# A change to a kernel

A Trainium2 kernel in raw Bass. Each change is traced through the code before it is run; then its result is given, and at the end why.

## The inputs

From the reference program:

~~~python
kernel_name = 'mk_adj_preln_d1_adj_256_38f256'
_drawn_inputs = setup_inputs
def setup_inputs(seed: int = 0):
    np.random.seed(seed)
    _w = jnp.asarray
    def _rec_inputs():
        import jax
        import jax.numpy as jnp
        _gk = jax.random.key(seed)
        x = -0.0005207 + 1.001 * jax.random.normal(jax.random.fold_in(_gk, 1), (8192, 256), jnp.float32)
        _w = (1.0 + jnp.arange(8192, dtype=jnp.float32)) ** -0.5
        _w = _w / _w.mean()
        _pij = jnp.clip(0.000488281 * _w[:, None] * _w[None, :], 0.0, 1.0)
        _a = jax.random.uniform(jax.random.fold_in(_gk, 2), (8192, 8192)) < _pij
        _a = jnp.logical_or(_a, jnp.eye(8192, dtype=bool))
        _af = _a.astype(jnp.float32)
        adj = _af
        return x, adj
    x, adj = _rec_inputs()
    def _L0_gnn_setup():
        import jax, jax.numpy as jnp
        import numpy as np
        N = 8192
        F = 256
        NEG_INF = -9000000000000000.0
        ALPHA = 0.2
        THRESH = 1e-06
        key = jax.random.key(seed)
        k1, k2, k3, k4 = jax.random.split(key, 4)
        x = jax.random.normal(k1, (N, F), jnp.float32)
        h0 = jax.random.normal(k2, (N, F), jnp.float32)
        limit = float(np.sqrt(6.0 / (2 * F + 1)) * 1.414)
        a = jax.random.uniform(k3, (2 * F, 1), jnp.float32, -limit, limit)
        temp = jnp.zeros((5,), jnp.float32)
        adj = jax.random.bernoulli(k4, 0.005, (N, N)).astype(jnp.float32)
        adj = jnp.maximum(adj, jnp.eye(N, dtype=jnp.float32))
        return {'x': x, 'h0': h0, 'a': a, 'temp': temp, 'adj': adj, 'l': 1}
    _L0_gnn_all = _L0_gnn_setup()
    _L0_gnn_in = {k: v for k, v in _L0_gnn_all.items() if k in ('h0', 'a', 'temp', )}
    del _L0_gnn_all
    return {
        "x": x,
        "adj": adj,
        "L0_gnn_h0": _L0_gnn_in["h0"],
        "L0_gnn_a": _L0_gnn_in["a"],
        "L0_gnn_temp": _L0_gnn_in["temp"],
    }
def setup_inputs(seed=0):
    import zlib
    import numpy as np
    out = dict(_drawn_inputs(seed))
    spreads = {'L0_gnn_temp': (0.0, 0.8)}
    factors = {}
    for name, (base, spread) in spreads.items():
        noise = np.random.default_rng([zlib.crc32(name.encode()), seed]).standard_normal(out[name].shape)
        drawn = base * np.exp(spread * noise) if base else spread * noise
        out[name] = jnp.asarray(drawn.astype(out[name].dtype))
    for name, factor in factors.items():
        out[name] = (out[name] * factor).astype(out[name].dtype)
    return out
~~~

## The kernel

This version passes the check below. Parts that the changes do not touch are left out, as marked.

~~~python
import concourse.bass as bass
from concourse import mybir
from contextlib import ExitStack
fp32 = mybir.dt.float32
i32 = mybir.dt.int32
bf16 = mybir.dt.bfloat16
ALU = mybir.AluOpType
ACT = mybir.ActivationFunctionType
AX = mybir.AxisListType
def adj_preln_kernel(nc, x, adj, h0, a, temp, out):
    N, F = x.shape
    P = 128
    NT = N // P
    AUG = F + 8
    COL_F2, COL_F1 = F, F + 1
    GT = 8
    HALF = N // 2
    NG = NT // GT
    CW = 1024
    CB = CW // P
    CP = N // CW // 2
# ... lines 22 to 28 left out
    NB = N // FW
    EMPTY = float(-2 ** (NB + 8))
    J0 = float(127 * FW - 1)
    OUT = float(2 * N)
    DENSE = 1000.0
    NEG = 9.0e15
    ALPHA = 0.2
# ... lines 36 to 38 left out
    with ctx:
        def sb(name, shape, dt=fp32):
            return ctx.enter_context(nc.sbuf_tensor(name, shape, dt))
        def pb(name, shape, dt=fp32):
            return ctx.enter_context(nc.psum_tensor(name, shape, dt))
        def sem(name):
            return ctx.enter_context(nc.semaphore(name))
        haug_d = nc.dram_tensor("haug_d", (N, AUG), fp32).ap()
        feat_d = nc.dram_tensor("feat_d", (N, F), fp32).ap()
        f2_d = nc.dram_tensor("f2_d", (NT, P), fp32).ap()
        dense_d = nc.dram_tensor("dense_d", (N, F), fp32).ap()
        pt_d = nc.dram_tensor("pt_d", (NT, P, N), fp32).ap()
        ident = sb("ident", [P, P])
        zeros = sb("zeros", [P, P])
        a_row = sb("a_row", [P, 2 * F])
# ... lines 54 to 57 left out
        F1 = sb("F1", [P, NT])
# ... lines 59 to 81 left out
        R = sb("R", [P, 6 * CW + 2 * CB * AUG + AUG])
        W2 = sb("W2", [P, 2, N])
        X = R[:, 0:2 * GT * F].rearrange("p (u b f) -> p u b f", u=2, b=GT)
        HO = 2 * GT * F
        H = R[:, HO:HO + 2 * GT * AUG].rearrange("p (u b f) -> p u b f", u=2, b=GT)
        SC = R[:, 0:2 * CW].rearrange("p (u c) -> p u c", u=2)
        PC = R[:, 2 * CW:4 * CW].rearrange("p (u c) -> p u c", u=2)
        PT = R[:, 4 * CW:6 * CW].rearrange("p (u c) -> p u c", u=2)
        HB = R[:, 6 * CW:6 * CW + 2 * CB * AUG].rearrange("p (u b f) -> p u b f", u=2, b=CB)
        FB = R[:, 6 * CW:6 * CW + 2 * CB * F].rearrange("p (u b f) -> p u b f", u=2, b=CB)
        EO = 6 * CW + 2 * CB * AUG
        HT = R[:, EO:EO + AUG]
        A = W2[:, 0, :]
        F2B = W2[:, 1, :]
        KS1, KC = KR + 1, KR + 2
        G = R[:, 0:2 * KS1 * AUG].rearrange("p (u k f) -> p u k f", u=2, k=KS1)
        KF = KS1 * F
        W2F = W2[:].rearrange("p u n -> p (u n)")
        RINGS = [(R[:] if v < 2 else W2F)[:, (v % 2) * KF:(v % 2 + 1) * KF].rearrange("p (k f) -> p k f", k=KS1) for v in range(RING)]
        XR, H0R, FR, OR = (W2F[:, 2 * KF + i * RING * F:2 * KF + (i + 1) * RING * F].rearrange("p (v f) -> p v f", v=RING) for i in range(4))
        RWR = W2F[:, 2 * KF + 4 * RING * F:2 * KF + 4 * RING * F + RING * P].rearrange("p (v e) -> p v e", v=RING)
        TR = W2F[:, 2 * KF + 4 * RING * F + RING * P:2 * KF + 4 * RING * F + RING * P + 2 * F].rearrange("p (u f) -> p u f", u=2)
        SG = sb("SG", [P, 2, N], bf16)
# ... lines 105 to 111 left out
        ABOVE = sb("ABOVE", [P, 1])
        DEG = sb("DEG", [P, 2, 2])
# ... lines 114 to 147 left out
        IDS = sb("IDS", [P, 2, KR], i32)
        HTS = sb("HTS", [P, 2, AUG])
        FTS = sb("FTS", [P, 2, F])
        XHO = sb("XHO", [P, 3, 2, F])
        XTS, H0S, OTS = (XHO[:, i] for i in range(3))
        KB = XHO[:, 0:2].rearrange("p a b f -> p a (b f)")
        COLS = XHO[:, 2].rearrange("p a f -> p (a f)")[:, 0:FW // 2].bitcast(bf16)
        VAL = sb("VAL", [P, K])
        TOP = sb("TOP", [P, K])
        SCR = sb("SCR", [P, 2, K + 1])
        WS = sb("WS", [P, 2, K + 1])
        WQ = sb("WQ", [P, K + 1])
        cnt = sb("cnt", [P, 16])
        msm = sb("msm", [P, 2, 10])
        ksm = sb("ksm", [1, 8])
        back = sb("back", [1, NT])
        ONE_R = sb("ONE_R", [1, NT])
        lkey = sb("lkey", [1, 3, NT])
        st = sb("st", [P, GT, 6])
        mv = sb("mv", [P, 5, GT])
        sm = sb("sm", [P, 2, 6, GT])
        jnk = DG[:].rearrange("p u k e -> p (u k e)").rearrange("p (b f) -> p b f", f=F)
# ... lines 170 to 175 stand in the diff
        TP = [pb(f"TP{u}", [P, CW]) for u in range(2)]
        ACCS = [pb(f"ACC{u}", [P, 2 * F])[:, 0:F] for u in range(2)]
        ACC = ACCS[0]
        MISC = pb("MISC", [P, 4 * P])
        MOV = pb("MOV", [P, 4 * P])
        SUMS, SPR = TP[0][:, FW:FW + 2 * KC], TP[1][:, FW:FW + K + 2]
        SPW = MISC[:, 0:K]
        KP = [TP[u][:, 0:FW] for u in range(2)]
        class Steps:
            def __init__(self, eng, s, base, per):
                self.eng, self.s, self.base, self.per, self.k = eng, s, base, per, 0
            def mark(self, ins):
                self.k += 1
                ins.then_inc(self.s, 1)
            def need(self):
                self.eng.wait_ge(self.s, self.base + self.k)
            def __call__(self, ins):
                self.mark(ins)
                self.need()
            def end(self):
                assert self.k == self.per, self.k
        consts_loaded = sem("consts_loaded")
        ident_made = sem("ident_made")
        exp_made = sem("exp_made")
        x_loaded = [sem(f"x_loaded{u}") for u in range(2)]
        x_free = [sem(f"x_free{u}") for u in range(2)]
        var_ready = sem("var_ready")
        sqrt_made = sem("sqrt_made")
        norm_ready = sem("norm_ready")
        h_made = sem("h_made")
        h_done = [sem(f"h_done{u}") for u in range(2)]
        h_stored = [sem(f"h_stored{u}") for u in range(2)]
        h_free = [sem(f"h_free{u}") for u in range(2)]
        pads_set = sem("pads_set")
        prep_step = sem("prep_step")
        self_step = sem("self_step")
        f2_turned = sem("f2_turned")
        f2_copied = sem("f2_copied")
        f2_stored = sem("f2_stored")
        adj_loaded = [[sem(f"adj_loaded{u}{h}") for h in range(2)] for u in range(2)]
        diag_loaded = sem("diag_loaded")
# ... lines 217 to 222 stand in the diff
        keys_taken = [sem(f"keys_taken{u}") for u in range(2)]
        def half(h):
            return slice(h * HALF, (h + 1) * HALF)
        def at_least(eng, s, v):
            if not (isinstance(v, int) and v <= 0):
                eng.wait_ge(s, v)
        def load_adj(sp, t, u, h):
            sp.dma_start(W2[:, u, half(h)], adj[t * P:(t + 1) * P, half(h)]).then_inc(adj_loaded[u][h], 16)
        def signs(act, t, q, u, h):
            act.wait_ge(adj_loaded[u][h], 16 * q + 16)
            nc.scalar.activation(SG[:, u, half(h)], W2[:, u, half(h)], ACT.Sign, scale=2.0 ** 100,
                                 bias=ABOVE[:], accum_out=DEG[:, u, h:h + 1]).then_inc(sg_ready[u][h], 1)
            if h == 0:
                nc.scalar.mul(SDG[:, u], ident[:], DROP[:, bass.ds(t, 1)]).then_inc(self_ready, 1)
        def fold(pe, t, q, u, b0, b1):
            if b0 == 0:
                at_least(pe, keys_taken[u], q)
                nc.tensor.matmul(KP[u], FOLD[:, 0], COLS[:], start=True, stop=False)
            for b in range(b0, b1):
                if b % (NB // 2) == 0:
                    pe.wait_ge(sg_ready[u][b // (NB // 2)], q + 1)
                nc.tensor.matmul(KP[u], FOLD[:, b], SG[:, u, b * FW:(b + 1) * FW], start=False, stop=False)
# ... lines 245 to 249 left out
        haug_g = haug_d.rearrange("(g b p) f -> g p b f", b=GT, p=P)
        with nc.Block() as block:
            @block.sync
            def _(sp):
                sp.dma_start(SELF[:], adj.rearrange("a b -> (a b)")[0:N * N:N + 1].rearrange("(t p) -> p t", p=P), allow_slow_non_contiguous=True).then_inc(diag_loaded, 16)
                sp.dma_start(a_row[:], a.rearrange("f one -> one f").broadcast_to([P, 2 * F])).then_inc(consts_loaded, 16)
                sp.dma_start(temp_b[:], temp.rearrange("(one k) -> one k", one=1).broadcast_to([P, 5])).then_inc(consts_loaded, 16)
                for g in range(NG):
                    sp.wait_ge(x_free[g % 2], g // 2 + 1)
                    sp.dma_start(X[:, g % 2], x_g[g]).then_inc(x_loaded[g % 2], 16)
# ... lines 260 to 262 left out
                for u in range(2):
                    for h in range(2):
                        sp.wait_ge(sg_ready[u][h], 1)
                        load_adj(sp, 2 + u, u, h)
            @block.gpsimd
            def _(pool):
                nc.gpsimd.memset(zeros[:], 0.0)
                nc.gpsimd.memset(H[:, :, :, F + 2:AUG], 0.0).then_inc(pads_set, 1)
                nc.gpsimd.memset(R[:, HO + 2 * GT * AUG:], 0.0)
                nc.gpsimd.memset(ONES_K[:], 1.0)
                nc.gpsimd.memset(ABOVE[:], -2.0 ** -27)
# ... lines 274 to 287 left out
                nc.gpsimd.iota(OFFS[:].rearrange("one (g s) -> one g s", s=FW // P), pattern=[[0, NT * P // FW], [-P, FW // P]], base=FW - P, channel_multiplier=0).then_inc(tri_set, 1)
                pool.wait_ge(tri_set, 1)
                nc.gpsimd.memset(NEGD[:, 0:1], 2.0 ** 20)
                nc.gpsimd.affine_select(out=TRI[:], in_=TRI[:], compare_op=ALU.is_gt, fill=0.0, base=0,
                                        pattern=[[1, P]], channel_multiplier=-1)
                nc.gpsimd.iota(back[:], pattern=[[-1, NT]], base=NT, channel_multiplier=0, allow_small_or_imprecise_dtypes=True)
                nc.gpsimd.memset(ident[:], 0.0).then_inc(ident_made, 1)
                pool.wait_ge(ident_made, 1)
                nc.gpsimd.affine_select(out=ident[:], in_=ident[:], compare_op=ALU.not_equal, fill=1.0, base=0,
                                        pattern=[[-1, P]], channel_multiplier=1).then_inc(ident_made, 1)
                for u in range(2):
                    pool.sem_inc(h_free[u], 1)
                with pool.Fori(0, NG // 2) as q:
# ... lines 301 to 303 left out
                    for u in range(2):
                        pool.wait_ge(h_stored[u], 16 * q + 16)
                        pool.sem_inc(h_free[u], 1)
            @block.scalar
            def _(act):
                act.wait_ge(consts_loaded, 32)
                nc.scalar.activation(coe[:], temp_b[:], ACT.Exp, scale=-1.0).then_inc(exp_made, 1)
                for u in range(2):
                    act.sem_inc(x_free[u], 1)
                for g in range(NG):
# ... lines 314 to 318 left out
                    for b in range(GT):
                        ins = nc.scalar.activation(H[:, u, b, 0:F], X[:, u, b], ACT.Relu,
                                                   bias=sm[:, u, 5, b:b + 1], scale=sm[:, u, 4, b:b + 1])
                    ins.then_inc(h_made, 1)
                    act.drain().then_inc(x_free[u], 1)
# ... lines 324 to 336 left out
            def _(dve):
                step = Steps(dve, prep_step, 0, 4 + 9 * NG)
                def stats(g):
                    u = g % 2
                    dve.wait_ge(x_loaded[u], 16 * (g // 2) + 16)
                    for b in range(GT):
                        ins = nc.vector.bn_stats(st[:, b, :], X[:, u, b])
                    step(ins)
# ... lines 345 to 348 left out
                    step(nc.vector.tensor_scalar(mv[:, 4], mv[:, 2], 1.0 / F, EPS, ALU.mult, ALU.add))
# ... lines 350 to 361 left out
                def dots(g, b0, b1):
# ... lines 363 to 365 left out
                    for b in range(b0, b1):
                        for k, (col, w) in enumerate(((COL_F1, a_row[:, 0:F]), (COL_F2, a_row[:, F:2 * F]))):
                            ins = nc.vector.scalar_tensor_tensor(jnk[:, 2 * b + k], H[:, u, b, 0:F], 1.0, w, ALU.mult, ALU.mult,
                                                                 accum_out=H[:, u, b, col:col + 1])
                    if b1 == GT:
                        step(ins)
                        nc.vector.tensor_copy(F1[:, g * GT:(g + 1) * GT], H[:, u, :, COL_F1])
# ... lines 373 to 376 left out
                for b in range(NB):
                    nc.vector.tensor_scalar_mul(FOLD[:, b], ident[:], float(2 ** (b + 8)))
                nc.vector.tensor_scalar_mul(COLS[:], KB[:, 0], 2.0 ** -8)
                nc.vector.tensor_scalar_mul(PLACE[:, FW - P:FW], ident[:], 2.0 ** 8).then_inc(fold_set, 1)
# ... lines 381 to 387 left out
                for g in range(NG):
# ... lines 389 to 394 left out
                    if g == 0:
                        own = Steps(dve, self_step, 0, 2)
                        dve.wait_ge(diag_loaded, 16)
                        own(nc.vector.tensor_scalar(SELF[:], SELF[:], 0.0, None, ALU.is_gt))
                        own(nc.vector.tensor_scalar(SELF2[:], SELF[:], 2 * NEG, -NEG, ALU.mult, ALU.add))
                        nc.vector.tensor_tensor(DROP[:], DROP[:], SELF[:], ALU.mult).then_inc(drop_set, 1)
                        own.end()
                step.end()
                dve.wait_ge(h_done[1], NG // 2)
                step = Steps(dve, self_step, 2, 3)
                step(nc.vector.tensor_tensor(SSELF[:], F1[:], F2[:], ALU.add))
                step(nc.vector.scalar_tensor_tensor(SSELF[:], SSELF[:], ALPHA, SSELF[:], ALU.mult, ALU.max))
                step(nc.vector.tensor_tensor(SSELF[:], SSELF[:], SELF2[:], ALU.min))
                nc.vector.tensor_scalar(SELF2[:], SELF[:], 2.0, float(-N), ALU.mult, ALU.add)
                step.end()
# ... lines 410 to 442 left out
        def turns(eng, body, head, stop, last, between=None):
# ... lines 444 to 447 left out
            with eng.Fori(head // 2, stop // 2) as q:
# ... lines 449 to 454 left out
        def slots_of(eng, t):
            return eng.value_load(CTL[0:1, bass.ds(t, 1), 0:1].rearrange("a b c -> a (b c)"), min_val=1, max_val=KS1)
        def arrival_of(eng, t):
            return eng.value_load(CTL[0:1, bass.ds(t, 1), 1:2].rearrange("a b c -> a (b c)"), min_val=16, max_val=16 * KS1 * NT)
        def gather_slots(pool, t, g, ids, table, w, arrived):
            slots = slots_of(pool, t)
            def one(k):
                with pool.If(slots > k + 1):
                    pool.indirect_dma_start(out=g[:, k, 0:w], out_offset=None, in_=table,
                                            in_offset=bass.IndirectOffsetOnAxis(ap=ids[:, k:k + 1], axis=0),
                                            bounds_check=N - 1, oob_is_err=False).then_inc(arrived, 16)
            def some(k):
                for i in range(k, k + KG):
                    one(i)
# ... lines 469 to 472 left out
        def gather_tail(pool, g, idt, table, w, arrived):
            pool.indirect_dma_start(out=g[:, KR, 0:w], out_offset=None, in_=table,
                                    in_offset=bass.IndirectOffsetOnAxis(ap=idt, axis=0),
                                    bounds_check=N - 1, oob_is_err=False).then_inc(arrived, 16)
        def first_slots(eng, slots, do):
            for k in range(KG):
                with eng.If(slots > k + 1):
                    do(k)
        def other_slots(eng, slots, do):
            def some(k):
                with eng.If(slots > k + 1):
                    for i in range(k, k + KG):
                        if i == k:
                            do(i)
                        else:
                            with eng.If(slots > i + 1):
                                do(i)
                    if k + KG < KR:
                        some(k + KG)
            some(KG)
        def diagonals(act, t, u, weights, begun, done):
            slots = slots_of(act, t)
            def one(k):
                nc.scalar.mul(DG[:, u, k], ident[:], weights[:, k:k + 1])
            first_slots(act, slots, one)
            act.drain().then_inc(begun, 1)
            other_slots(act, slots, one)
            act.drain().then_inc(done, 1)
        def first_products(pe, slots, u, g):
            nc.tensor.matmul(ACCS[u], ZB[:], COLS[:, 0:F], start=True, stop=False)
            first_slots(pe, slots, lambda k: nc.tensor.matmul(ACCS[u], DG[:, u, k], g[:, k, 0:F], start=False, stop=False))
        def other_products(pe, slots, u, g, rw, done):
            other_slots(pe, slots, lambda k: nc.tensor.matmul(ACCS[u], DG[:, u, k], g[:, k, 0:F], start=False, stop=False))
            nc.tensor.matmul(ACCS[u], rw, g[:, KR, 0:F], start=False, stop=True).then_inc(done, 1)
        with nc.Block() as block:
# ... lines 508 to 513 stand in the diff
                        sp.dma_start(HTS[:, us], haug_d[bass.ds(ts * P, P), :]).then_inc(own_h_loaded[us], 16)
                    if live(4):
                        ts, qs, us = earlier(t, q, u, 4)
                        sp.wait_ge(feat_made, ts + 1)
                        sp.dma_start(feat_d[bass.ds(ts * P, P), :], FTS[:, us]).then_inc(feat_kept[us], 16)
                    if live(-4):
                        for h in range(2):
                            sp.wait_ge(sg_ready[u][h], q + 2)
                            sp.dma_start(W2[:, u, half(h)], adj[bass.ds(t * P + 4 * P, P), half(h)]).then_inc(adj_loaded[u][h], 16)
# ... lines 523 to 529 stand in the diff
            def _(act):
                def weights(t, q, u):
                    act.wait_ge(top_ready, t + 1)
                    nc.scalar.activation(WS[:, u], SCR[:, u], ACT.Exp, bias=msm[:, u, 1:2],
                                         accum_out=msm[:, u, 2:3]).then_inc(w_made, 1)
                    act.wait_ge(w_made, t + 1)
                    nc.scalar.activation(WQ[:], WS[:, u], ACT.Square, accum_out=msm[:, u, 3:4])
                    nc.scalar.copy(SW[:, bass.ds(t, 1)], WS[:, u, K:K + 1]).then_inc(sums_ready, 1)
                    diagonals(act, t, u, WS[:, u], diag_begun, diag_ready)
                    nc.scalar.copy(WGT[:, bass.ds(t, 1)].rearrange("p a k -> p (a k)"), WS[:, u, 0:KR])
                    nc.scalar.copy(IDX[:, bass.ds(t, 1)].rearrange("p a k -> p (a k)"), IDS[:, u])
                    nc.scalar.copy(JT[:, bass.ds(t, 1)], IDT[:, u:u + 1])
                    act.wait_ge(sums_ready, t + 1)
                    nc.scalar.copy(ZQ[:, bass.ds(t, 1)].rearrange("p a k -> p (a k)"), msm[:, u, 2:4]).then_inc(lists_kept, 1)
                def body(t, q, u, live):
                    if live(-2):
                        act.wait_ge(deg_taken, t + 1)
                        signs(act, t + 2, q + 1, u, 0)
                    if live(2):
                        weights(*earlier(t, q, u, 2))
                    if live(-2):
                        signs(act, t + 2, q + 1, u, 1)
# ... lines 552 to 554 left out
                with act.Fori(NT // 2 - 2, NT // 2) as q:
# ... lines 556 to 558 left out
            def _(pool):
                def body(t, q, u, live):
                    pool.wait_ge(ctl_ready, t + 1)
                    pool.wait_ge(prod_ready, t + 1)
                    gather_slots(pool, t, G[:, u], IDS[:, u], haug_d, AUG, gathered[u])
                    pool.wait_ge(tail_ready, t + 1)
                    pool.sem_inc(tail_begun, 1)
                    gather_tail(pool, G[:, u], IDT[:, u:u + 1], haug_d, AUG, gathered[u])
                turns(pool, body, 0, NT, NT)
            @block.tensor
            def _(pe):
                def body(t, q, u, live):
                    tb, qb, ub = earlier(t, q, u, 2)
                    if live(2):
                        pe.wait_ge(parts_ready, tb + 1)
                        nc.tensor.matmul(MOV[:, 0:K], RT[:, ub], M24[:], start=True, stop=False)
                        nc.tensor.matmul(MOV[:, 0:KR], ident[:], U[:], start=False, stop=True).then_inc(moved, 1)
# ... lines 576 to 597 left out
                pe.sem_inc(prod_ready, 2)
                nc.tensor.transpose(MISC[0:NT, 0:P], F2[:], ident[:]).then_inc(f2_turned, 1)
                turns(pe, body, 2, NT - 2, NT + 2)
            @block.vector
            def _(dve):
# ... lines 603 to 605 left out
                def body(t, q, u, live):
# ... lines 607 to 609 left out
                    kk = K if isinstance(t, int) and t < HEAD else KL
                    per = 29 + 4 * (kk > 16)
                    A_ = Steps(dve, s1_step, t * 33 if kk > 16 else t * 29 + 4 * HEAD, per)
                    B_, C_ = (Steps(dve, s_, t_ * n_, n_) for s_, t_, n_ in ((s2_step, tb, 4), (s3_step, tc, 8)))
                    m, s = msm[:, ub], msm[:, uc]
                    col = bass.ds(t, 1)
                    cb, cc = bass.ds(tb, 1), bass.ds(tc, 1)
                    deg, want, empty, n, neq, base, n_all, D, pre, left, end = (cnt[:, i:i + 1] for i in range(11))
# ... lines 618 to 634 left out
                    if on_b:
                        dve.wait_ge(moved, tb + 1)
                        B_.mark(ts(scr, MOV[:, 0:K], F1[:, cb], None, ALU.add))
# ... lines 638 to 640 left out
                    if on_b:
                        B_.need()
                        B_.mark(stt(scr, scr, ALPHA, scr, ALU.mult, ALU.max))
# ... lines 644 to 655 left out
                    if on_b:
                        B_.need()
                        B_.mark(nc.vector.reduce_max(m[:, 0:1], SCR[:, ub], AX.X))
# ... lines 659 to 694 left out
                    if on_c:
                        C_.need()
                        C_.mark(stt(coef, SW[:, cc], invz, coef, ALU.mult, ALU.add))
# ... lines 698 to 702 left out
                    if on_b:
                        dve.wait_ge(w_spread, tb + 1)
                        stt(JNKW[:], IOTAK, kb, SPW, ALU.is_equal, ALU.mult, accum_out=m[:, 8:9]).then_inc(we_made, 1)
# ... lines 706 to 714 left out
                    if on_c:
                        C_.need()
                        dve.wait_ge(own_h_loaded[uc], 16 * qc + 16)
                        C_.mark(ts(T0[:], HTS[:, uc, 0:F], coef, None, ALU.mult))
# ... lines 719 to 738 left out
                    if on:
# ... lines 740 to 742 left out
                        ts(empty, deg, float(-N), DENSE, ALU.is_equal, ALU.mult)
# ... lines 744 to 746 left out
                        A_(stt(VAL[:], TOP[:], 0.0, ONES_K[:], ALU.is_gt, ALU.mult, accum_out=n))
# ... lines 748 to 753 left out
                        ts(PENM[:, u], VAL[:], 2 * NEG, -NEG, ALU.mult, ALU.add)
# ... lines 755 to 758 left out
                        A_(stt(JNKD[:], SUMS[:, 0:KS1], float(P), ONES_K[:, 0:KS1], ALU.is_gt, ALU.mult, accum_out=D))
                        A_.mark(ts(CTL[0:1, col, 0], D[0:1], 0.0, None, ALU.add))
                        A_.mark(stt(JNKP[:], IOTAE[:, 0:KC], D, SUMS[:, KC:2 * KC], ALU.is_equal, ALU.mult, accum_out=pre))
                        ts(FLG[0:1, col], SUMS[0:1, KS1:KC], float(P), None, ALU.is_gt)
                        A_.mark(ts(left, n_all, D, 0.0, ALU.subtract, ALU.max))
                        A_.need()
                        dve.sem_inc(ctl_ready, 1)
                        A_.mark(ts(AGE[:], IOTAE[:], pre, None, ALU.is_ge))
                        A_.mark(tt(end, pre, left, ALU.add))
                        A_.mark(tt(ED[:, K + 1:K + 2], pre, D, ALU.subtract))
                        A_.need()
                        stt(RE[:, u], IOTAE[:], end, AGE[:], ALU.is_lt, ALU.mult).then_inc(edges_ready, 1)
# ... lines 771 to 778 left out
                        A_(stt(JNKV[:], IOTAK, ke, SPR[:, 0:K], ALU.is_equal, ALU.mult, accum_out=VE[:]))
                        ts(IDT[:, u:u + 1], VE[:], OUT, None, ALU.add).then_inc(tail_ready, 1)
                        ts(RT[:, u], IOTA1[:], ROWE[:, col], None, ALU.is_equal)
                        A_.end()
                    if on_b:
                        B_.end()
                    if on_c:
                        C_.end()
                turns(dve, body, HEAD, NT, NT + 3, lambda: nc.vector.memset(TOPR[:, KL:K], 0.0))
                list_step = sem("list_step")
                step = Steps(dve, list_step, 0, 7 + 2 * (NT // 8) + NT // RING)
                dve.wait_ge(lists_kept, NT)
                nc.vector.reciprocal(INVZ[:], ZQ[:, :, 0])
                step(ts(lkey[:, 0], FLG[:], -1.0, 1.0, ALU.mult, ALU.add))
                step(tt(lkey[:, 0], CTL[:, :, 0], lkey[:, 0], ALU.mult))
                step(ts(CTL[:, :, 0], lkey[:, 0], 1.0, None, ALU.max))
                step(ts(lkey[:, 1], CTL[:, :, 0], 16.0, None, ALU.mult))
                step(tt(ROWS[:], ZQ[:, :, 1], INVZ[:], ALU.mult))
                nc.vector.scalar_tensor_tensor(ROWS[:], ROWS[:], 0.5, INVZ[:], ALU.mult, ALU.mult)
                for r in range(1, NT // RING):
                    step(tt(lkey[:, 1, RING * r:RING * r + RING], lkey[:, 1, RING * r:RING * r + RING],
                            lkey[:, 1, RING * (r - 1):RING * r], ALU.add))
                nc.vector.tensor_copy(ARR[:], lkey[:, 1])
                step(stt(lkey[:, 0], FLG[:], 0.0, ONE_R[:], ALU.is_gt, ALU.mult, accum_out=ksm[:, 3:4]))
                nc.vector.tensor_copy(COUNT[:], ksm[:, 3:4])
                step(tt(lkey[:, 1], lkey[:, 0], back[:], ALU.mult))
                for i in range(NT // 8):
                    a_, b_ = 1 - i % 2, i % 2
                    step(mx(lkey[:, 2, 8 * i:8 * i + 8], lkey[:, a_]))
                    step(swap(lkey[:, b_], lkey[:, 2, 8 * i:8 * i + 8], lkey[:, a_], 0.0))
# ... lines 809 to 823 stand in the diff
        pt_ready = [sem(f"pt_ready{u}") for u in range(2)]
        pt_stored = [sem(f"pt_stored{u}") for u in range(2)]
        pt_free = [sem(f"pt_free{u}") for u in range(2)]
        acc_ready = sem("acc_ready")
        acc_free = sem("acc_free")
        d_step = sem("d_step")
        feat_ready = sem("feat_ready")
        feat_stored = sem("feat_stored")
        feat_free = sem("feat_free")
        haug_c = haug_d.rearrange("(c b p) f -> c p b f", b=CB, p=P)
        feat_c = feat_d.rearrange("(c b p) f -> c p b f", b=CB, p=P)
        def rows_of(dram, d, w):
            return dram[bass.ds(d * P, P), 0:w]
        def each_dense(eng, body):
            count = eng.value_load(COUNT[0:1, 0:1], min_val=0, max_val=NT)
            with eng.If(count > 0):
                with eng.Fori(0, count) as n:
                    body(n)
            with eng.Else():
# ... lines 843 to 862 stand in the diff
                act.wait_ge(f2b_loaded, 16)
                act.sem_inc(a_free, 1)
                def body(n):
# ... lines 866 to 917 stand in the diff
                    step(nc.vector.reciprocal(dsm[:, 3:4], dsm[:, 2:3]))
                    step(nc.vector.reduce_sum(dsm[:, 4:5], Qc[:], AX.X))
                    step(nc.vector.tensor_tensor(dsm[:, 5:6], dsm[:, 4:5], dsm[:, 3:4], ALU.mult))
# ... lines 921 to 926 stand in the diff
                    dve.wait_ge(feat_ready, n + 1)
                    dve.sem_inc(acc_free, 1)
                    step.end()
                each_dense(dve, body)
            @block.gpsimd
            def _(pool):
                def body(n):
                    d = tile_of(pool, n)
# ... lines 935 to 941 stand in the diff
                            pool.wait_ge(mm_done[u], cc + 2)
                            pool.sem_inc(pt_free[u], 1)
                    pool.wait_ge(feat_ready, n + 1)
                    pool.dma_start(feat_d[bass.ds(d * P, P), :], FT).then_inc(feat_stored, 16)
                    pool.wait_ge(feat_stored, 16 * n + 16)
                    pool.sem_inc(feat_free, 1)
                each_dense(pool, body)
            @block.tensor
            def _(pe):
                for u in range(2):
                    pe.sem_inc(mm_done[u], 1)
                    pe.sem_inc(tp_done[u], 1)
# ... lines 954 to 971 stand in the diff
            step(nc.vector.scalar_tensor_tensor(s[:, 0:1], rows, coe[:, 1:2], one_c0[:, 0:1], ALU.mult, ALU.add))
            step(nc.vector.tensor_tensor(s[:, 1:2], s[:, 0:1], coe[:, 3:4], ALU.mult))
            step(nc.vector.tensor_tensor(s[:, 1:2], coe[:, 1:2], s[:, 1:2], ALU.subtract))
            step(nc.vector.tensor_tensor(s[:, 1:2], s[:, 1:2], invz, ALU.mult))
            step(nc.vector.scalar_tensor_tensor(t, fr, s[:, 0:1], xr, ALU.mult, ALU.add))
            step(nc.vector.scalar_tensor_tensor(t, h0r, one_c0[:, 1:2], t, ALU.mult, ALU.add))
            if products:
                products[2].wait_ge(products[0], products[1])
            return nc.vector.scalar_tensor_tensor(o, acc, s[:, 1:2], t, ALU.mult, ALU.add)
        SGF = SG[:].rearrange("p u w -> p (u w)").bitcast(fp32)
        PT2 = SGF[:, 0:2 * CW].rearrange("p (u c) -> p u c", u=2)
        FB2 = SGF[:, 2 * CW:2 * CW + 2 * CB * F].rearrange("p (u b f) -> p u b f", u=2, b=CB)
        XD, H0D, FD, OD = (SGF[:, 2 * CW + 2 * CB * F + i * F:2 * CW + 2 * CB * F + (i + 1) * F] for i in range(4))
        ACC2 = MOV[:, 0:F]
        p2_loaded = [sem(f"p2_loaded{u}") for u in range(2)]
        p2_used = [sem(f"p2_used{u}") for u in range(2)]
        own_loaded = sem("own_loaded")
        acc2_ready = sem("acc2_ready")
        acc2_free = sem("acc2_free")
        e_step = sem("e_step")
        out_ready = sem("out_ready")
# ... lines 993 to 1006 left out
        def ring_turns(eng, body, rounds, lag):
            for t in range(RING * rounds):
                body(t, 0, t, lambda l: 0 <= t - l < NT)
            with eng.Fori(rounds, NT // RING) as r:
# ... lines 1011 to 1016 left out
        with nc.Block() as block:
            @block.sync
            def _(sp):
# ... lines 1020 to 1029 left out
                def dense(n):
# ... lines 1031 to 1035 left out
                    with sp.Fori(0, CP) as c2:
                        for u in range(2):
                            sp.wait_ge(p2_used[u], n * CP + c2 + 1)
                            sp.dma_start(PT2[:, u], pt_d[bass.ds(n, 1), :, bass.ds((2 * c2 + u) * CW, CW)].rearrange("n p c -> (n p) c")).then_inc(p2_loaded[u], 16)
                            sp.dma_start(FB2[:, u], feat_c[bass.ds(2 * c2 + u, 1)].rearrange("c p b f -> (c p) b f")).then_inc(p2_loaded[u], 16)
# ... lines 1041 to 1043 left out
                    sp.sem_inc(own_free, 1)
                def place(n):
# ... lines 1046 to 1048 left out
                    sp.sem_inc(own_free, 1)
                sp.sem_inc(own_free, 1)
# ... lines 1051 to 1063 left out
            def _(pool):
                def body(t, r, v, live):
                    pool.wait_ge(staged, t + 1)
                    gather_slots(pool, t, RINGS[v], IDR[:, v], feat_d, F, gathered2[v])
                    gather_tail(pool, RINGS[v], IDT[:, v:v + 1], feat_d, F, gathered2[v])
                ring_turns(pool, body, 0, 0)
            @block.tensor
            def _(pe):
# ... lines 1072 to 1079 left out
                def dense(n):
                    pe.wait_ge(acc2_free, n + 1)
                    nc.tensor.matmul(ACC2, zeros[:], a_row[:, 0:F], start=True, stop=False)
                    with pe.Fori(0, CP) as c2:
                        for u in range(2):
                            cc = n * CP + c2
                            pe.wait_ge(p2_loaded[u], 32 * cc + 32)
                            for b in range(CB):
                                ins = nc.tensor.matmul(ACC2, PT2[:, u, b * P:(b + 1) * P], FB2[:, u, b], start=False, stop=False)
                            ins.then_inc(p2_used[u], 1)
                    nc.tensor.matmul(ACC2, zeros[:], a_row[:, 0:F], start=False, stop=True).then_inc(acc2_ready, 1)
                for u in range(2):
                    pe.sem_inc(p2_used[u], 1)
                pe.sem_inc(prod2_ready, RING)
# ... lines 1094 to 1096 left out
            def _(dve):
                def coefs():
                    step = Steps(dve, coefs_made, 0, 5)
# ... lines 1100 to 1104 left out
                    step.end()
# ... lines 1106 to 1111 left out
                def finish(t, r, v):
                    step = Steps(dve, s4_step, t * 2, 2)
# ... lines 1114 to 1120 left out
                    step.end()
                def body(t, r, v, live):
                    if live(0):
                        stage(t, v)
                    if isinstance(t, int) and t == 1:
                        coefs()
                    if isinstance(t, int) and t == 3:
# ... lines 1128 to 1130 left out
                def dense(n):
                    d = tile_of(dve, n)
                    step = Steps(dve, e_step, n * 7, 7)
                    nc.vector.tensor_copy(dsm[:, 3:4], INVZ[:, bass.ds(d, 1)])
                    step(nc.vector.tensor_copy(dsm[:, 6:7], ROWS[:, bass.ds(d, 1)]))
                    dve.wait_ge(own_loaded, 48 * n + 48)
                    dve.wait_ge(acc2_ready, n + 1)
                    last = out_steps(step, ACC2, XD, FD, H0D, dsm[:, 3:4], dsm[:, 6:7], dsm[:, 8:10], T0[:], OD)
                    last.then_inc(out_ready, 1)
                    dve.wait_ge(out_ready, n + 1)
                    dve.sem_inc(acc2_free, 1)
                    step.end()
                dve.sem_inc(acc2_free, 1)
                dve.sem_inc(out_made, RING)
                ring_turns(dve, body, 1, 3)
_INS = ['x', 'adj', 'L0_gnn_h0', 'L0_gnn_a', 'L0_gnn_temp']
# ... lines 1147 to 1164 left out
~~~

## The check

Each version is built for the chip and then run in the instruction-level simulator with its race detector on. The run must end, and the outputs must be finite and agree with the reference within bounds. A version can fail by a data race, a semaphore race, a deadlock, NaN or inf, wrong values, a read of memory that it has not written, or a refusal by the build. The simulator fills memory that was never written with NaN and refuses most reads of bytes that still belong to an earlier tile.

## Change 1, to the kernel above

~~~diff
--- before.py
+++ after.py
@@ -170,6 +170,7 @@
         f2t = sb("f2t", [NT, P])
         dsm = sb("dsm", [P, 16])
         Zc = sb("Zc", [P, 2 * CP])
+        Mc = sb("Mc", [P, 2 * CP])
         Qc = sb("Qc", [P, 2 * CP])
         T0 = sb("T0", [P, F])
         XT, H0T, OT, FT, T2 = XTS[:, 0], H0S[:, 0], OTS[:, 0], FTS[:, 0], FTS[:, 1]
@@ -217,6 +218,7 @@
         tri_set = sem("tri_set")
         fold_set = sem("fold_set")
         drop_set = sem("drop_set")
+        f2b_loaded = sem("f2b_loaded")
         sg_ready = [[sem(f"sg_ready{u}{h}") for h in range(2)] for u in range(2)]
         folded = sem("folded")
         self_ready = sem("self_ready")
@@ -508,6 +510,11 @@
             @block.sync
             def _(sp):
                 def body(t, q, u, live):
+                    if isinstance(t, int) and t == NT - 2:
+                        for h in range(2):
+                            sp.wait_ge(sg_ready[1][h], NT // 2)
+                        sp.wait_ge(f2_stored, 16)
+                        sp.dma_start(F2B, f2_d.rearrange("t p -> (t p)").rearrange("(one n) -> one n", one=1).broadcast_to([P, N])).then_inc(f2b_loaded, 16)
                     if live(2):
                         ts, qs, us = earlier(t, q, u, 2)
                         at_least(sp, feat_made, ts - 1)
@@ -523,7 +530,6 @@
                 sp.wait_ge(f2_copied, 1)
                 sp.dma_start(f2_d, f2t[:]).then_inc(f2_stored, 16)
                 turns(sp, body, 4, NT - 4, NT + 4)
-                sp.wait_ge(f2_stored, 16)
                 for u in range(2):
                     sp.wait_ge(feat_kept[u], 16 * (NT // 2))
             @block.scalar
@@ -809,15 +815,18 @@
                 step(ts(lkey[:, 0], lkey[:, 2], -1.0, float(NT), ALU.mult, ALU.add))
                 ts(LIST[:], lkey[:, 0], float(NT - 1), None, ALU.min)
                 step.end()
-        f2b_loaded = sem("f2b_loaded")
-        a_loaded = sem("a_loaded")
+        a_loaded = [sem(f"a_loaded{u}") for u in range(2)]
+        ht_loaded = sem("ht_loaded")
+        sgn_ready = [sem(f"sgn_ready{u}") for u in range(2)]
+        sgn_free = [sem(f"sgn_free{u}") for u in range(2)]
+        lr_ready = [sem(f"lr_ready{u}") for u in range(2)]
         a_free = sem("a_free")
         hb_loaded = [sem(f"hb_loaded{u}") for u in range(2)]
         mm_done = [sem(f"mm_done{u}") for u in range(2)]
         sc_ready = [sem(f"sc_ready{u}") for u in range(2)]
-        sc_free = [sem(f"sc_free{u}") for u in range(2)]
         att_step = sem("att_step")
         max_ready = sem("max_ready")
+        max_parts = sem("max_parts")
         pc_ready = [sem(f"pc_ready{u}") for u in range(2)]
         sq_done = [sem(f"sq_done{u}") for u in range(2)]
         tp_done = [sem(f"tp_done{u}") for u in range(2)]
@@ -843,20 +852,35 @@
                 eng.nop()
         def tile_of(eng, n):
             return eng.value_load(LIST[0:1, bass.ds(n, 1)], min_val=0, max_val=NT - 1)
+        SGD = SG[:, 0, 0:2 * CW].rearrange("p (u c) -> p u c", u=2)
+        SQJ = SG[:, 1, 0:2 * CW].rearrange("p (u c) -> p u c", u=2)
+        def chunk(buf, c2, u):
+            return buf[:, bass.ds((2 * c2 + u) * CW, CW)]
+        def ahead(eng, n, begin, end):
+            begin(0, 0)
+            with eng.Fori(0, CP - 1) as c2:
+                begin(c2, 1)
+                end(c2, 0)
+                begin(c2 + 1, 0)
+                end(c2, 1)
+            begin(CP - 1, 1)
+            end(CP - 1, 0)
+            end(CP - 1, 1)
         with nc.Block() as block:
             @block.sync
             def _(sp):
                 def body(n):
                     d = tile_of(sp, n)
                     sp.wait_ge(a_free, n + 1)
-                    sp.dma_start(A, adj[bass.ds(d * P, P), :]).then_inc(a_loaded, 16)
+                    with sp.Fori(0, CP) as c2:
+                        for u in range(2):
+                            sp.dma_start(chunk(A, c2, u), adj[bass.ds(d * P, P), bass.ds((2 * c2 + u) * CW, CW)]).then_inc(a_loaded[u], 16)
                     sp.wait_ge(feat_free, n + 1)
-                    sp.dma_start(HT, haug_d[bass.ds(d * P, P), :]).then_inc(a_loaded, 16)
+                    sp.dma_start(HT, haug_d[bass.ds(d * P, P), :]).then_inc(ht_loaded, 16)
                     with sp.Fori(0, CP) as c2:
                         for u in range(2):
                             sp.wait_ge(mm_done[u], n * CP + c2 + 1)
                             sp.dma_start(HB[:, u], haug_c[bass.ds(2 * c2 + u, 1)].rearrange("c p b f -> (c p) b f")).then_inc(hb_loaded[u], 16)
-                sp.dma_start(F2B, f2_d.rearrange("t p -> (t p)").rearrange("(one n) -> one n", one=1).broadcast_to([P, N])).then_inc(f2b_loaded, 16)
                 each_dense(sp, body)
             @block.scalar
             def _(act):
@@ -866,52 +890,59 @@
                     d = tile_of(act, n)
                     with act.Fori(0, CP) as c2:
                         for u in range(2):
-                            act.wait_ge(sc_free[u], n * CP + c2 + 1)
-                            act.wait_ge(f2b_loaded, 16)
-                            nc.scalar.activation(SC[:, u], F2B[:, bass.ds((2 * c2 + u) * CW, CW)], ACT.Identity,
-                                                 bias=F1[:, bass.ds(d, 1)]).then_inc(sc_ready[u], 1)
+                            act.wait_ge(sgn_free[u], n * CP + c2 + 1)
+                            act.wait_ge(a_loaded[u], 16 * (n * CP + c2) + 16)
+                            nc.scalar.activation(SGD[:, u], chunk(A, c2, u), ACT.Sign, scale=2.0 ** 100, bias=ABOVE[:]).then_inc(sgn_ready[u], 1)
                     act.wait_ge(max_ready, n + 1)
-                    with act.Fori(0, CP) as c2:
-                        for u in range(2):
-                            act.wait_ge(tp_done[u], n * CP + c2 + 1)
-                            act.wait_ge(f2b_loaded, 16)
-                            nc.scalar.activation(PC[:, u], A[:, bass.ds((2 * c2 + u) * CW, CW)], ACT.Exp,
-                                                 bias=dsm[:, 1:2], accum_out=Zc[:, bass.ds(2 * c2 + u, 1)]).then_inc(pc_ready[u], 1)
-                            act.wait_ge(pc_ready[u], n * CP + c2 + 1)
-                            nc.scalar.activation(SC[:, u], PC[:, u], ACT.Square,
-                                                 accum_out=Qc[:, bass.ds(2 * c2 + u, 1)]).then_inc(sq_done[u], 1)
+                    def score(c2, u):
+                        nc.scalar.activation(SC[:, u], chunk(A, c2, u), ACT.Identity, bias=F1[:, bass.ds(d, 1)]).then_inc(sc_ready[u], 1)
+                    def weigh(c2, u):
+                        cc = n * CP + c2
+                        act.wait_ge(tp_done[u], cc + 1)
+                        act.wait_ge(lr_ready[u], cc + 1)
+                        nc.scalar.activation(PC[:, u], SC[:, u], ACT.Exp,
+                                             bias=dsm[:, 1:2], accum_out=Zc[:, bass.ds(2 * c2 + u, 1)]).then_inc(pc_ready[u], 1)
+                        act.wait_ge(pc_ready[u], cc + 1)
+                        nc.scalar.activation(SQJ[:, u], PC[:, u], ACT.Square,
+                                             accum_out=Qc[:, bass.ds(2 * c2 + u, 1)]).then_inc(sq_done[u], 1)
+                    ahead(act, n, score, weigh)
                     act.drain().then_inc(a_free, 1)
                 each_dense(act, body)
             @block.vector
             def _(dve):
+                dve.wait_ge(f2b_loaded, 16)
                 for u in range(2):
-                    dve.sem_inc(sc_free[u], 1)
+                    dve.sem_inc(sgn_free[u], 1)
                     dve.sem_inc(pt_free[u], 1)
+                    dve.sem_inc(pt_ready[u], 1)
                 dve.sem_inc(acc_free, 1)
                 dve.sem_inc(feat_free, 1)
                 def body(n):
                     d = tile_of(dve, n)
                     with dve.Fori(0, CP) as c2:
                         for u in range(2):
-                            dve.wait_ge(a_loaded, 32 * n + 32)
                             cc = n * CP + c2
-                            step = Steps(dve, att_step, (cc * 2 + u) * 3, 3)
-                            Ac = A[:, bass.ds((2 * c2 + u) * CW, CW)]
-                            step(nc.vector.tensor_scalar(Ac, Ac, 0.0, 2 * NEG, ALU.is_gt, ALU.mult))
-                            dve.wait_ge(sc_ready[u], cc + 1)
-                            step(nc.vector.scalar_tensor_tensor(SC[:, u], SC[:, u], ALPHA, SC[:, u], ALU.mult, ALU.max))
-                            step(nc.vector.scalar_tensor_tensor(Ac, Ac, -NEG, SC[:, u], ALU.add, ALU.min))
-                            dve.sem_inc(sc_free[u], 1)
-                            step.end()
-                    step = Steps(dve, d_step, n * 11, 11)
-                    step(nc.vector.reduce_max(dsm[:, 0:1], A, AX.X))
+                            dve.wait_ge(sgn_ready[u], cc + 1)
+                            nc.vector.scalar_tensor_tensor(chunk(A, c2, u), SGD[:, u], NEG, chunk(F2B, c2, u), ALU.mult, ALU.min).then_inc(att_step, 1)
+                            dve.wait_ge(att_step, 2 * cc + u + 1)
+                            dve.sem_inc(sgn_free[u], 1)
+                            nc.vector.reduce_max(Mc[:, bass.ds(2 * c2 + u, 1)], chunk(A, c2, u), AX.X)
+                    dve.drain().then_inc(max_parts, 1)
+                    dve.wait_ge(max_parts, n + 1)
+                    step = Steps(dve, d_step, n * 13, 13)
+                    step(nc.vector.reduce_max(dsm[:, 10:11], Mc[:], AX.X))
+                    step(nc.vector.tensor_scalar(dsm[:, 11:12], F1[:, bass.ds(d, 1)], dsm[:, 10:11], None, ALU.add))
+                    step(nc.vector.scalar_tensor_tensor(dsm[:, 0:1], dsm[:, 11:12], ALPHA, dsm[:, 11:12], ALU.mult, ALU.max))
                     nc.vector.tensor_scalar_mul(dsm[:, 1:2], dsm[:, 0:1], -1.0).then_inc(max_ready, 1)
-                    with dve.Fori(0, CP) as c2:
-                        for u in range(2):
-                            cc = n * CP + c2
-                            dve.wait_ge(pt_free[u], cc + 1)
-                            dve.wait_ge(tp_done[u], cc + 2)
-                            nc.vector.tensor_copy(PT[:, u], TP[u][:]).then_inc(pt_ready[u], 1)
+                    def leak(c2, u):
+                        dve.wait_ge(sc_ready[u], n * CP + c2 + 1)
+                        nc.vector.scalar_tensor_tensor(SC[:, u], SC[:, u], ALPHA, SC[:, u], ALU.mult, ALU.max).then_inc(lr_ready[u], 1)
+                    def turned(c2, u):
+                        cc = n * CP + c2
+                        dve.wait_ge(pt_free[u], cc + 1)
+                        dve.wait_ge(tp_done[u], cc + 2)
+                        nc.vector.tensor_copy(PT[:, u], TP[u][:]).then_inc(pt_ready[u], 1)
+                    ahead(dve, n, leak, turned)
                     for u in range(2):
                         dve.wait_ge(sq_done[u], (n + 1) * CP)
                     step(nc.vector.reduce_sum(dsm[:, 2:3], Zc[:], AX.X))
@@ -921,6 +952,7 @@
                     step(nc.vector.scalar_tensor_tensor(dsm[:, 6:7], dsm[:, 5:6], 0.5, dsm[:, 3:4], ALU.mult, ALU.mult))
                     nc.vector.tensor_copy(INVZ[:, bass.ds(d, 1)], dsm[:, 3:4])
                     step(nc.vector.tensor_copy(ROWS[:, bass.ds(d, 1)], dsm[:, 6:7]))
+                    dve.wait_ge(ht_loaded, 16 * n + 16)
                     dve.wait_ge(acc_ready, n + 1)
                     last = feat_steps(step, ACC, HT[:, 0:F], dsm[:, 3:4], dsm[:, 6:7], dsm[:, 7:8], T0[:], FT)
                     last.then_inc(feat_ready, 1)
@@ -935,7 +967,7 @@
                     with pool.Fori(0, CP) as c2:
                         for u in range(2):
                             cc = n * CP + c2
-                            pool.wait_ge(pt_ready[u], cc + 1)
+                            pool.wait_ge(pt_ready[u], cc + 2)
                             pool.dma_start(pt_d[bass.ds(n, 1), :, bass.ds((2 * c2 + u) * CW, CW)].rearrange("n p c -> (n p) c"),
                                            PT[:, u]).then_inc(pt_stored[u], 16)
                             pool.wait_ge(pt_stored[u], cc * 16 + 16)
@@ -954,18 +986,21 @@
                 def body(n):
                     pe.wait_ge(acc_free, n + 1)
                     nc.tensor.matmul(ACC, zeros[:], a_row[:, 0:F], start=True, stop=False)
-                    with pe.Fori(0, CP) as c2:
-                        for u in range(2):
-                            cc = n * CP + c2
-                            pe.wait_ge(pc_ready[u], cc + 1)
-                            for b in range(CB):
-                                ins = nc.tensor.transpose(TP[u][:, b * P:(b + 1) * P], PC[:, u, b * P:(b + 1) * P], ident[:])
-                            ins.then_inc(tp_done[u], 1)
-                            pe.wait_ge(pt_ready[u], cc + 1)
-                            pe.wait_ge(hb_loaded[u], 16 * cc + 16)
-                            for b in range(CB):
-                                ins = nc.tensor.matmul(ACC, PT[:, u, b * P:(b + 1) * P], HB[:, u, b, 0:F], start=False, stop=False)
-                            ins.then_inc(mm_done[u], 1)
+                    def turn(c2, u):
+                        cc = n * CP + c2
+                        pe.wait_ge(pt_ready[u], cc + 1)
+                        pe.wait_ge(pc_ready[u], cc + 1)
+                        for b in range(CB):
+                            ins = nc.tensor.transpose(TP[u][:, b * P:(b + 1) * P], PC[:, u, b * P:(b + 1) * P], ident[:])
+                        ins.then_inc(tp_done[u], 1)
+                    def multiply(c2, u):
+                        cc = n * CP + c2
+                        pe.wait_ge(pt_ready[u], cc + 2)
+                        pe.wait_ge(hb_loaded[u], 16 * cc + 16)
+                        for b in range(CB):
+                            ins = nc.tensor.matmul(ACC, PT[:, u, b * P:(b + 1) * P], HB[:, u, b, 0:F], start=False, stop=False)
+                        ins.then_inc(mm_done[u], 1)
+                    ahead(pe, n, turn, multiply)
                     nc.tensor.matmul(ACC, zeros[:], a_row[:, 0:F], start=False, stop=True).then_inc(acc_ready, 1)
                 each_dense(pe, body)
         def out_steps(step, acc, xr, fr, h0r, invz, rows, s, t, o, products=None):
~~~

### Trace

1. Hunks in order.
- `Mc`: [P, 2*CP] fp32, which is 32 bytes per partition.
- `f2b_loaded` moves up to the first group of semaphores.
- Sync in the list block: at `t == NT - 2` it waits for both `sg_ready[1][h]` and for `f2_stored`, then loads F2B, which is W2[:, 1]. The trailing `f2_stored` wait goes.
- Semaphores: `a_loaded` becomes a pair. `ht_loaded`, `sgn_ready`, `sgn_free`, `lr_ready` and `max_parts` are new. `sc_free` goes.
- `SGD` and `SQJ` are bf16 views of SG. `chunk` and `ahead` are helpers.
- Dense sync: A is loaded in 2*CP chunks, and HT has its own semaphore.
- Dense scalar: signs of chunks, then score and weigh interleaved.
- Dense vector: masked min into A, partial maxima, leak and turned interleaved, with 13 steps.
- Pool: waits `pt_ready` at cc + 2. Tensor: turn and multiply interleaved.

2. Constants: N = 8192, P = 128, NT = 64, CW = 1024, CP = 4, CB = 8. Each `u` has four chunks per dense tile.

3. Is the early F2B load safe over W2[:, 1]? Odd tiles 1..63 give 32 signs per half, and the wait is `NT // 2` = 32. The last adjacency load into slot 1 is tile 63, issued at t = 59, and its Sign reads precede the count of 32. With `turns(sp, body, 4, NT - 4, NT + 4)`, t = 62 falls in the unrolled tail, so it is an int.

Could the wait block what act needs for tile 63? Act issues that sign in its t = 61 body, after weights of tile 59. Sync's own-row load for 59 came at t = 61, before this wait. No cycle appears in the printed lines. `sp.wait_ge(f2_stored, 16)` precedes the DRAM read.

4. Who waits for F2B? Vector does `dve.wait_ge(f2b_loaded, 16)` before its first chunk, and act waits too. Both waits want the only increment of 16.

5. The A chunks. The writer is:
`with sp.Fori(0, CP) as c2: for u in range(2): sp.dma_start(chunk(A, c2, u), ...).then_inc(a_loaded[u], 16)`.
Only `sp.wait_ge(a_free, n + 1)` stands before the loop, with no wait inside. At n = 0 sync therefore issues chunks 0, 2, 4, 6 on `a_loaded[0]` and 1, 3, 5, 7 on `a_loaded[1]`, and all eight may be in flight.
The reader is `act.wait_ge(a_loaded[u], 16 * (n * CP + c2) + 16)`. For n = 0, u = 0 the thresholds are 16, 32, 48, 64.

Question: does 16 mean that chunk 0 has landed? The Trainium skill (DMA: Bandwidth & Descriptors) says a DMA's 16 is made of separate +1 writes by up to 16 engines that finish independently. It says that two DMAs in flight on one semaphore let a later DMA's early completions fill an earlier one's count. Here each chunk spans 128 partitions, so k = 16. Fifteen engines can finish chunk 0 while one of them also finishes chunk 2: the count reads 16 with one share of chunk 0 missing. The same queue is no order of completion either.
Nothing else orders chunk 0's data before the Sign: `sgn_free[u]` concerns SGD only. Only the fourth wait, 64, is a full sum. So the waits for 16, 32 and 48 can be met by different increments.

6. Was this already present? The old kernel waited `a_loaded` for `32 * n + 32`, the sum of everything outstanding. `hb_loaded[u]` holds one load in flight because of `mm_done[u]`, and p2's pair of loads is waited at 32 together. The partial wait over several loads is new with this change.

7. Do the dense loops run at all? The mean of `_w` before scaling is near 0.022, so node 0 has weight near 45 and expected degree near 0.000488 * 8192 * 45, about 180. The low rows far exceed a list of a few dozen slots, so COUNT should be above zero, though the values of K and KR are left out. Even without that, the instructions stand in the program, though they would not run.

8. Masking. Act writes SGD; vector waits `sgn_ready[u]` at cc + 1 and writes A over what act has read. It then waits `att_step` at 2 * cc + u + 1: values 1, 2, ..., 8 for n = 0, one increment each. `sgn_free[u]` then releases SGD. Sign gives -1 for a zero thanks to ABOVE, so the min gives -NEG or f2. Leaky ReLU is monotone, so taking the maximum before it is sound. After adding f1 and multiplying by 0.2, masked entries still vanish in Exp.

9. Maxima. The eight `reduce_max` writes to Mc are closed by `dve.drain().then_inc(max_parts, 1)` and its wait. Steps: the old 11 lose one and gain three, giving 13, as written. dsm columns 10 and 11 lie within 16.

10. `ahead` on act and vector. Act runs score(0,0), score(0,1), weigh(0,0), score(1,0), weigh(0,1). Score(1,0) overwrites SC[0] after weigh(0,0) has waited `pc_ready[0]`, so its Exp has read SC[0]. Vector runs leak(0,0), leak(0,1), turned(0,0), leak(1,0). Weigh needs `lr_ready[u]` at cc + 1, then `tp_done[u]`. Square now writes SQJ, so it no longer touches SC. The last pair is leak(3,1), turned(3,0), turned(3,1), matching act.

11. Tensor. Turn(0,0) wants `pt_ready[0]` >= 1, which vector's preset gives. Turn(1,0) wants 2, after turned(0,0) has emptied TP[0]. Multiply(0,0) wants 2 and turned(1,0) wants `pt_free[0]` >= 2, which follows multiply(0,0) and pool's store. Multiply(0,0) precedes turn(1,0), so there is no cycle. Pool's cc + 2 matches the preset.

12. Reuse of A and HT. `a_free` follows act's drain after the last score, and vector's reads of A ended before `max_ready`. HT has one load in flight, waited at `16 * n + 16`, and `feat_free` guards its overwrite. SG's users in the earlier block lie in another Block.

13. Weighing. Buffers, step counts and the interleaving hold. The fault is `a_loaded[u]`: partial thresholds over up to four DMAs outstanding on one semaphore. It is structural and met at the first dense tile. The form expected first is a semaphore race, ahead of the data race on A that follows from it; the remaining doubt is whether the checker treats one queue's loads as ordered.

Verdict before the run: it fails with a semaphore race (chance of passing: 14 in 100).

### Result

The version failed with a semaphore race.

~~~text
SemaphoreRace: Activation (I-7401) waits for semaphore $171 a_loaded0 >= 16, which can be met by SP (I-4400) (incremented it to 16) and also by SP (I-4400) (incremented it to 48): on hardware the wait may pass after either.
~~~

## Trying a fix

Step 5 found it. Activation's wait `a_loaded0 >= 16` is the Sign's first; SP (I-4400), the looped chunk load, raises the count to 16 and 48 with no wait between. Each load must follow the landing of its predecessor on that semaphore; waiting there needs no new semaphore.

~~~diff
--- before.py
+++ after.py
@@ -873,7 +873,12 @@
                     d = tile_of(sp, n)
                     sp.wait_ge(a_free, n + 1)
-                    with sp.Fori(0, CP) as c2:
+                    def fetch(c2, u):
+                        sp.dma_start(chunk(A, c2, u), adj[bass.ds(d * P, P), bass.ds((2 * c2 + u) * CW, CW)]).then_inc(a_loaded[u], 16)
+                    for u in range(2):
+                        fetch(0, u)
+                    with sp.Fori(1, CP) as c2:
                         for u in range(2):
-                            sp.dma_start(chunk(A, c2, u), adj[bass.ds(d * P, P), bass.ds((2 * c2 + u) * CW, CW)]).then_inc(a_loaded[u], 16)
+                            sp.wait_ge(a_loaded[u], 16 * (n * CP + c2))
+                            fetch(c2, u)
                     sp.wait_ge(feat_free, n + 1)
                     sp.dma_start(HT, haug_d[bass.ds(d * P, P), :]).then_inc(ht_loaded, 16)
~~~

Each later increment of `a_loaded[u]` now follows the increments that the previous threshold counted, so no partial share can fill it; `a_free` separates the tiles. The first pair is issued before the loop, so no wait asks for zero, and four loads per semaphore still make 16 * CP. No other engine need act for these waits, so they add no cycle. The remaining risk is a second fault in the interleaved dense loops or the early F2B load. Chance of passing: 80 in 100.

The patched version passed the check.

The run confirms the diagnosis and the count: `sp.wait_ge(a_loaded[u], 16 * (n * CP + c2))` cures the fault; the patched version was not run on a chip. It adds more order than needed: at most two chunk loads are in flight instead of eight. A separate semaphore for each outstanding load would cure the fault too, and all eight loads could stay in flight together. No printed place repeats the slip.

## Why change 1 failed

The deciding rule comes from the Trainium skill's DMA page: each participating engine posts its own +1, so a later DMA's early completions can fill an earlier one's count. Before the change, the wait for `32 * n + 32` was the sum of both loads outstanding on the semaphore. On a chip, by that page, Sign could read a chunk of A that has only partly landed (not run).

The trace in hindsight. The forecast before the run was right, and step 5 decided it; the recount agrees. Step 3 is loose in one detail: it places act's sign of tile 63 after the weights of tile 59, but the printed body issues half 0 before those weights and half 1 after them; the last of the two is still after them, so its argument stands. Step 10 names the two waits of `weigh` in the wrong order: the code waits for `tp_done[u]` and then for `lr_ready[u]`; both stand before the Exp, so its conclusion stands. Step 7 left open whether the dense loops run, with K and KR in left-out lines; the message quotes increments in them, which settles that they were reached. The doubt in step 13, whether one queue's loads count as ordered, is settled too: the checker does not treat them so. Step 3 rested partly on the unprinted body of `turns`; the patched version keeps the early F2B load, the presets and `ahead` unchanged, which supports steps 3 and 8 to 12 in the simulator only.

To carry over. When one bulk load is split into several DMAs so that the consumer can start early, compare each wait with the sum of all increments that may be in flight on that semaphore; a threshold below that sum races unless every increment that it does not count is ordered after the wait, or after the increments that it counts. A wait for the previous load before the next one is issued on the same semaphore gives that order, and so does holding the next load until the consumer has passed its wait; a separate semaphore per outstanding load removes the sharing.
